# A change to a kernel

A Trainium2 kernel in raw Bass. Each change is traced through the code before it is run; then its result is given, and at the end why.

## The inputs

The reference program's inputs, by name, type and shape:

~~~text
x: float32 [8, 128, 128]
cond_8: float32 [8, 8]
L0_cond_W_base: float32 [128, 128]
L0_cond_b_base: float32 [128]
L0_cond_As: float32 [8, 16, 128]
L0_cond_Bs: float32 [8, 128, 16]
L0_ffn_router_w: float32 [8, 128]
L0_ffn_w1: float32 [8, 512, 128]
L0_ffn_b1: float32 [8, 512]
L0_ffn_w2: float32 [8, 128, 512]
L0_ffn_b2: float32 [8, 128]
L1_cond_W_up: float32 [8, 256, 128]
L1_cond_b_up: float32 [8, 256]
L1_cond_W_gate: float32 [8, 256, 128]
L1_cond_b_gate: float32 [8, 256]
L1_cond_W_down: float32 [8, 128, 256]
L1_cond_b_down: float32 [8, 128]
L1_ffn_Wg: float32 [128, 8]
L1_ffn_W1: float32 [8, 128, 512]
L1_ffn_b1: float32 [8, 512]
L1_ffn_W2: float32 [8, 512, 128]
L1_ffn_b2: float32 [8, 128]
~~~

## The kernel

This version passes the check below. Parts that the changes do not touch are left out, as marked.

~~~python
from contextlib import ExitStack
import numpy as np
import concourse.bass as bass
from concourse import mybir
P = 128
T, C = 1024, 128
NC = T // P
E = 8
R = 16
F = 512
NF = F // P
FW = F + NF
H = 256
K = 2
LORA_SCALE = 32.0 / R
RING = 4
WB_RING = 4
NB = K * T // P
NPAIR = NB + E - 1
CAP = 256
NH = CAP // P
ROW = C + E
SPARSE = 7
SPREADS = 4
PLANES = 5
DENSE = E - SPARSE
NJ = P // E
DIGITS = [2.0 ** -(5 + 4 * s) for s in range(6)]
STEPS = len(DIGITS)
NEG = -3.0e38
# ... lines 31 to 33 left out
I16 = mybir.dt.int16
U32 = mybir.dt.uint32
ALU = mybir.AluOpType
ACT = mybir.ActivationFunctionType
AX = mybir.AxisListType
_WIDTHS = [("ident", P), ("tri", P), ("iota", P), ("rev", E), ("pcol", K), ("lt", NC * E), ("le", E),
# ... lines 40 to 44 left out
CONSTS = _n
BO, RT, CR, WB, LA, BB = 0, P, P + E, P + 2 * E, 2 * P + 2 * E, 3 * P + 2 * E
FIRST = BB + 1
B2R, C2R, CNR = 0, E * C, 2 * E * C
ROWS = CNR + NC * E
WU, WG, WD, BU, BG, BD = 0, H, 2 * H, 3 * H, 3 * H + 2, 3 * H + 4
CW = 3 * H + 5
# ... lines 52 to 54 left out
    def put(name, v):
        a, b = _AT[name]
        t[:, a:b] = v
# ... lines 58 to 78 left out
def adaln_moe(nc, xT, x, first, second, rows, w1, w2, cond_w, gate_w, v1, c1, v2, consts, out):
    with ExitStack() as ctx:
        def sb(name, shape, dt=F32):
            return ctx.enter_context(nc.sbuf_tensor(name, shape, dt))
        def sem(name):
            return ctx.enter_context(nc.semaphore(name))
        rows0 = nc.dram_tensor("rows0", (T, C), F32).ap()
        rows1 = nc.dram_tensor("rows1", (T, ROW), F32).ap()
        picked = nc.dram_tensor("picked", (K * T, C), F32).ap()
        plane = [nc.dram_tensor(f"plane{e}", (T, C), F32).ap() for e in range(PLANES)]
        bank = [ctx.enter_context(nc.psum_tensor(f"bank{i}", [P, 512], F32)) for i in range(8)]
        xT_sb = sb("xT_sb", [P, T])
        x_sb = sb("x_sb", [P, NC, C])
        first_sb = sb("first_sb", [P, FIRST])
        bT_sb = first_sb[:, BO:BO + E * R]
        rt_sb = first_sb[:, RT:RT + E]
# ... lines 95 to 111 left out
        def const(name):
            a, b = _AT[name]
            return cst[:, a:b]
        tri = sb("tri", [P, P], BF16)
        iota = sb("iota", [P, P], BF16)
# ... lines 117 to 123 left out
        bsc = sb("bsc", [P, T])
        w_eff = sb("w_eff", [P, T])
# ... lines 126 to 150 left out
        sidx = sb("sidx", [P, NB], I32)
        gidx = sb("gidx", [P, NB], I32)
        shifted = sb("shifted", [P, NC, E])
        expd = sb("expd", [P, NC, E])
        zsum = sb("zsum", [P, NC])
        dif2 = sb("dif2", [P, NC])
        scrap = sb("scrap", [P, 1])
        wt = sb("wt", [P, K, NC])
        den = sb("den", [P, NC])
        den2 = sb("den2", [P, NC])
# ... lines 161 to 163 left out
        y0 = sb("y0", [P, 3 * NC, C])
        yt = sb("yt", [P, 2, C])
        got = sb("got", [P, K, NC, C])
        xa = bsc[:].rearrange("p (c d) -> p c d", c=NC)
# ... lines 168 to 176 left out
        spread1h = [spread_lo[:, 0:T], spread_lo[:, T:2 * T], spread_hi[:, 0:T], spread_hi[:, T:2 * T]]
        thirds = w2_sb[:, 3 * T:3 * T + SPREADS * 3 * C // 2].bitcast(BF16).rearrange("p (n k d) -> p n k d", n=SPREADS, k=3)
        left = w2_sb[:, T:T + SPREADS * C].rearrange("p (n d) -> p n d", n=SPREADS)
        idx1f = sb("idx1f", [P, SPREADS])
        part = [(w1_sb, w2_sb)[e // 4][:, T * (e % 4):T * (e % 4) + T] for e in range(PLANES)]
        x1 = c_tok
        carg = sb("carg", [1, NC, E])
        cmax = sb("cmax", [1, NC])
        cexp = sb("cexp", [1, NC], I32)
        x1T = sb("x1T", [P, 2, P])
        su = sb("su", [P, 2, 2, P])
        hid = sb("hid", [P, 2, 2, P])
        dT = w_eff
        row = sb("row", [P, NC, ROW])
        sc = sb("sc", [P, NC, E])
        th = got[:, 0].rearrange("p c d -> p (c d)")
        scT = got[:, 1].rearrange("p c d -> p (c d)")
        reached = bsc[:].bitcast(BF16)[:, 0:T]
        count = sb("count", [P, 1])
        coarse_n = sb("coarse_n", [P, 2, NC])
# ... lines 197 to 205 left out
        SHARE = 2 * CAP
# ... lines 207 to 229 left out
        dve = sem("dve_steps")
# ... lines 231 to 234 left out
        bsc_ready, w_summed, w_eff_ready, cols_ready = (sem(n) for n in (
            "bsc_ready", "w_summed", "w_eff_ready", "cols_ready"))
# ... lines 237 to 239 left out
        projected, c_tok_ready, rows0_written = sem("projected"), sem("c_tok_ready"), sem("rows0_written")
        mask_ready, prefix, onehots, slots = (sem(n) for n in ("mask_ready", "prefix", "onehots", "slots"))
        idx_ready, exi_ready, shift_ready, exp_ready = (sem(n) for n in (
            "idx_ready", "exi_ready", "shift_ready", "exp_ready"))
        held_in, held_ready, sidx_ready, pairm_ready, y0_cleared, yt_ready = (sem(n) for n in (
            "held_in", "held_ready", "sidx_ready", "pairm_ready", "y0_cleared", "yt_ready"))
        gathered = [sem(f"gathered_{q}") for q in range(RING)]
        x_turned, xsT_ready, w1_now_ready, h_ready, hT_ready, y_ready, y_kept, scattered, xa_ready = (
            sem(n) for n in ("x_turned", "xsT_ready", "w1_now_ready", "h_ready", "hT_ready",
                             "y_ready", "y_kept", "scattered", "xa_ready"))
        PIECES = [(0, 1), (1, 2), (2, 4), (4, NC)]
        got_in = [sem(f"got_in_{h}") for h in range(len(PIECES))]
        x1_ready, x1_turned, x1T_ready, upgate, silu_ready, hid_ready, down, dT_ready = (sem(n) for n in (
            "x1_ready", "x1_turned", "x1T_ready", "upgate", "silu_ready", "hid_ready", "down", "dT_ready"))
        d_turned, row_ready, logits1, tanh_ready, scT_ready, s_turned, sc_ready, rows1_written = (sem(n) for n in (
            "d_turned", "row_ready", "logits1", "tanh_ready", "scT_ready", "s_turned", "sc_ready", "rows1_written"))
        enough_ready, counted, tau_ready, tau_spread, gteq_ready, prefix1, onehot1, slots1, idx1_ready = (sem(n) for n in (
# ... lines 257 to 267 left out
        yd_kept = sem("yd_kept")
        iota_ready, spread_ready, summed = sem("iota_ready"), sem("spread_ready"), sem("summed")
        W1_EARLY, W2_EARLY = 5, 4
        GATHERS_AHEAD = SPARSE
        SCATTERS = NH * SPARSE - SPREADS
        SUM_BANKS = (5, 3)
        CHUNKS = T // CAP
        HEAD = DENSE * CHUNKS
        UNITS = HEAD + SPARSE
        unit = [(True, SPARSE + d // CHUNKS, d % CHUNKS) for d in range(HEAD)] + [(False, e, 0) for e in range(SPARSE)]
        UP_BANKS = (2, 4, 5, 3)
        SCORE_BANKS = (0, 7)
        def y_bank(n, h):
            return 6 + n % 2 if n < HEAD else (6, 7, 1)[(NH * (n - HEAD) + h) % 3]
        TOK_PIECES = [(0, 4), (4, 6), (6, NC)]
        def rows0_of(c0, c1_):
            return rows0.rearrange("(p c) d -> p c d", p=P)[:, c0:c1_]
        def picked_of(k, c0, c1_):
            return picked.rearrange("(k p c) d -> k p c d", k=K, c=NC)[k, :, c0:c1_]
        block = ctx.enter_context(nc.Block())
        @block.sync
        def _(sp):
            def load(dst, src, s):
                sp.dma_start(dst, src).then_inc(s, 16)
            load(first_sb[:], first, in_first)
            load(xT_sb[:], xT, in_xT)
# ... lines 294 to 299 left out
            for g, (c0, c1_) in enumerate(TOK_PIECES[:-1]):
                sp.wait_ge(c_tok_ready, g + 1)
                load(rows0_of(c0, c1_), c_tok[:, c0:c1_], rows0_written)
            def load_cond(b):
                e = sp.value_load(cexp[0:1, b:b + 1], min_val=0, max_val=E - 1)
                load(cw_sb[:, b], cond_w[bass.ds(e, 1)].rearrange("o p w -> (o p) w"), in_cw)
            load(w1_sb[:, W1H:], w1[:, W1H:], in_w1_late)
            load(gw_sb[:], gate_w, in_gw)
            load(c1_sb[:], c1, in_gw)
            sp.wait_ge(x_turned, 3)
            load(w2_sb[:, W2H:], w2[:, W2H:], in_w2_late)
            sp.wait_ge(cexp_ready, 1)
            for e in range(E):
                sp.wait_ge(x_turned, 2 * e + 1)
                load_cond(e)
                sp.wait_ge(x_turned, 2 * e + 2)
                load(v1_sb[:, e], v1[:, e * F:(e + 1) * F], in_v)
                load(v2_sb[:, e].rearrange("p f c -> p (f c)"), v2[:, e * NF * C:(e + 1) * NF * C], in_v)
            load(x_sb[:], x.rearrange("(c p) d -> p c d", p=P), in_x)
            load(c2b_sb[:].rearrange("p e c -> p (e c)"), rows[:, C2R:C2R + E * C].to_broadcast([P, E * C]), in_c2b)
            sp.wait_ge(scattered, NB * 16)
            for h, (c0, c1_) in enumerate(PIECES):
                load(got[:, 0, c0:c1_], picked_of(0, c0, c1_), got_in[h])
            sp.wait_ge(x1_ready, NC)
            sp.wait_ge(zero_ready, 1)
            for e in range(PLANES):
                load(plane[e].rearrange("(p r) d -> p (r d)", p=P), zero, zeroed)
            sp.wait_ge(row_ready, NC)
            sp.wait_ge(sc_ready, 2)
            load(rows1.rearrange("(p c) d -> p c d", p=P), row[:], rows1_written)
            for e in range(PLANES):
                sp.wait_ge(added[e], 16 * min(NH, SCATTERS - NH * e))
                load(part[e], plane[e].rearrange("(p c) d -> p (c d)", p=P), part_in[e])
            for g in range(2):
                sp.wait_ge(out_ready, g + 1)
                load(out.rearrange("(c p) d -> p c d", p=P)[:, 4 * g:4 * g + 4], x1[:, 4 * g:4 * g + 4], out_done)
            sp.wait_ge(out_done, 32)
        @block.gpsimd
        def _(pool):
            pool.memset(y0[:, 0:NB], 0.0).then_inc(y0_cleared, 1)
            pool.wait_ge(idx_ready, 1)
            pool.wait_ge(rows0_written, 16 * len(TOK_PIECES))
            def rows_at(idx, i):
                return bass.IndirectOffsetOnAxis(ap=idx[:, i:i + 1].bitcast(U32), axis=0)
            def gather(b):
                if b >= RING:
                    pool.wait_ge(x_turned, b - RING + 1)
                pool.indirect_dma_start(out=xs[:, b % RING], out_offset=None, in_=rows0,
                                        in_offset=rows_at(gidx, b)).then_inc(gathered[b % RING], 16)
            def scatter(b):
                pool.wait_ge(y_kept, min(b + E, NPAIR))
                pool.indirect_dma_start(out=picked, out_offset=rows_at(sidx, b), in_=y0[:, b],
                                        in_offset=None).then_inc(scattered, 16)
            for b in range(1, NB):
                gather(b)
            pool.wait_ge(sidx_ready, 1)
            for b in range(NB):
                scatter(b)
            pool.wait_ge(got_in[0], 32)
            pool.memset(zero, 0.0).then_inc(zero_ready, 1)
            pool.iota(iota_t, [[1, NC], [NC, P]], base=0, channel_multiplier=0,
                      allow_small_or_imprecise_dtypes=True).then_inc(iota_ready, 1)
            def gather1(e):
                pool.wait_ge(idx1_ready, e + 1)
                for h in range(NH):
                    i = e * NH + h
                    pool.indirect_dma_start(out=xg[:, i], out_offset=None, in_=rows1,
                                            in_offset=rows_at(idx1, i)).then_inc(gathered1[e], 16)
            def add(e):
                for h in range(min(NH, SCATTERS - NH * e)):
                    pool.wait_ge(y1_kept, NH * e + h + 1)
                    i = e * NH + h
                    pool.indirect_dma_start(out=plane[e], out_offset=rows_at(idx1, i), in_=y1[:, e % Y1_RING, h],
                                            in_offset=None).then_inc(added[e], 16)
            pool.wait_ge(hlf1h_ready, 1)
            pool.tensor_tensor(hlfv[:, :, :, 1], hlf1h[:].rearrange("p (c e) h -> p c e h", e=E),
                               const("cval").unsqueeze(2).unsqueeze(3).to_broadcast([P, NC, E, NH]), ALU.mult).then_inc(hlfv_ready[1], 1)
            pool.wait_ge(rows1_written, 16)
            for e in range(GATHERS_AHEAD):
                gather1(e)
            pool.wait_ge(zeroed, 16 * PLANES)
            for e in range(PLANES):
                add(e)
# ... lines 383 to 385 left out
        def _(pe):
            ident = const("ident")
            def keep_warm(out_bank, n):
                for _ in range(n):
                    pe.matmul(out_bank[:], ones[:], ones[:].unsqueeze(1).to_broadcast([P, 4, P]), start=True, stop=True)
            pe.wait_ge(consts_ready, 1)
            keep_warm(bank[7], 6)
            pe.wait_ge(in_first, 16)
            pe.matmul(bank[0][:, 0:E], bT_sb, rt_sb, start=True, stop=True).then_inc(m1_ready, 1)
            keep_warm(bank[7], 1)
            rt_all = rt_sb.unsqueeze(1).to_broadcast([P, NC, E])
            pe.matmul(bank[1][:, 0:NC * E], wb_sb, rt_all, start=True, stop=False)
            pe.wait_ge(m1s_ready, 1)
            pe.matmul(bank[1][:, 0:NC * E], a_sb, m1s[:].rearrange("p b e -> p (b e)"), start=False, stop=True)
            pe.matmul(bank[1][:, NC * E:2 * NC * E], bb_sb.to_broadcast([P, P]), rt_all, start=True, stop=True).then_inc(g_ready, 1)
            keep_warm(bank[7], 3)
            pe.wait_ge(in_xT, 16)
# ... lines 403 to 409 left out
            def sum_weights(g):
                pe.wait_ge(bsc_ready, 4 * g + 4)
                pe.matmul(bank[2 + g][:], a_sb, bsc[:, 512 * g:512 * g + 512], start=False, stop=True).then_inc(w_summed, 1)
            def project(g):
                c0, c1_ = TOK_PIECES[g]
                pe.wait_ge(w_eff_ready, c0 // 4 + 1)
                for c in range(c0, c1_):
                    mm = pe.matmul(bank[(5, 6, 4)[g]][:, P * (c - c0):P * (c - c0) + P], xT_sb[:, P * c:P * c + P],
                                   w_eff[:, P * c:P * c + P], start=True, stop=True)
                mm.then_inc(projected, 1)
            def running_counts(out_ap, m, width, last=True):
                pe.matmul(out_ap[:, 0:NC * width], tri[:], m[:, 0:NC * width], start=True, stop=False)
                for d in range(1, NC):
                    pe.matmul(out_ap[:, d * width:NC * width], ones[:], m[:, 0:(NC - d) * width],
                              start=False, stop=last and d == NC - 1)
# ... lines 425 to 444 left out
            def pick_first():
                pe.wait_ge(c_tok_ready, len(TOK_PIECES))
                for n, k in enumerate((1, 0)):
                    pe.wait_ge(pick0_ready[k], 1)
                    for c in range(NC):
                        mm = pe.matmul(bank[4][:, 0:P], c_tok[:, c], pick0[k][:, c],
                                       start=(n == 0 and c == 0), stop=(n == K - 1 and c == NC - 1))
                mm.then_inc(x_turned, 1)
            pick_first()
            keep_warm(bank[3], 2)
            def turn_x(b):
                pe.wait_ge(gathered[b % RING], 16 * ((b - 1) // RING) + 16)
                if b >= 2:
                    pe.wait_ge(xsT_ready, b - 1)
                pe.transpose(bank[b % 2][:, 0:P], xs[:, b % RING], ident).then_inc(x_turned, 1)
            expert = {0: 0}
            def load_expert(j):
                expert[j] = pe.value_load(exi[0:1, j:j + 1], min_val=max(0, j - NB + 1), max_val=min(j, E - 1))
            def up(j):
                if j:
                    pe.wait_ge(w1_now_ready, j)
                else:
                    pe.wait_ge(in_w1, 16)
                pe.wait_ge(xsT_ready, min(j, NB - 1) + 1)
                if j >= 2:
                    pe.wait_ge(hT_ready, j - 1)
# ... lines 471 to 476 left out
            def down0(j):
                e = expert[j]
                pe.wait_ge(hT_ready, j + 1)
                if j >= 2:
                    pe.wait_ge(yt_ready, j - 1)
                for f in range(NF):
                    mm = pe.matmul(bank[6 + j % 2][:, 0:C], hT[:, j % 2, P * f:P * f + P],
                                   w2_sb[:, bass.ds(e * (NF * C) + f * C, C)], start=(f == 0), stop=(f == NF - 1))
                mm.then_inc(y_ready, 1)
# ... lines 486 to 495 left out
                if j == 2:
                    pe.wait_ge(in_w2, 16)
                if j == 2 + W2_EARLY:
                    pe.wait_ge(in_w2_late, 16)
                if 0 <= j - 2 < NPAIR:
                    down0(j - 2)
            keep_warm(bank[0], 26)
            pe.wait_ge(in_cw, 16 * NC)
            def turn_x1(b):
                pe.wait_ge(x1_ready, b + 1)
                if b >= 1:
                    pe.wait_ge(x1T_ready, b)
                pe.transpose(bank[0][:, 0:P], x1[:, b], ident).then_inc(x1_turned, 1)
            def up_gate(b):
                pe.wait_ge(x1T_ready, b + 1)
                if b >= 2:
                    pe.wait_ge(hid_ready, b - 1)
                for m in range(4):
                    mm = pe.matmul(bank[2 + b % 2][:, P * m:P * m + P], cw_sb[:, b, P * m:P * m + P], x1T[:, b % 2],
                                   start=True, stop=True)
                mm.then_inc(upgate, 1)
            def down1(b):
                pe.wait_ge(hid_ready, b + 1)
                if b >= 2:
                    pe.wait_ge(dT_ready, b - 1)
                for h in range(2):
                    mm = pe.matmul(bank[4 + b % 2][:, 0:P], cw_sb[:, b, WD + P * h:WD + P * h + P],
                                   hid[:, b % 2, h], start=(h == 0), stop=(h == 1))
                mm.then_inc(down, 1)
            def turn_d(b):
                pe.wait_ge(dT_ready, b + 1)
                if b >= 2:
                    pe.wait_ge(tanh_ready, b - 1)
                pe.matmul(bank[(7, 1)[b % 2]][:, 0:P], gw_sb[:], dT[:, P * b:P * b + P],
                          start=True, stop=True).then_inc(logits1, 1)
                if b >= 1:
                    pe.wait_ge(row_ready, b)
                pe.transpose(bank[6][:, 0:P], dT[:, P * b:P * b + P], ident).then_inc(d_turned, 1)
# ... lines 534 to 562 left out
            def turn_scores(g):
                for c in range(4 * g, 4 * g + 4):
                    pe.wait_ge(scT_ready, c + 1)
                    mm = pe.transpose(bank[SCORE_BANKS[g]][:, P * (c % 4):P * (c % 4) + P], scT[:, P * c:P * c + P], ident)
                mm.then_inc(s_turned, 1)
            def count_experts(s):
                pe.wait_ge(enough_ready, s + 1)
                if s == 0:
                    for i in range(2):
                        mm = pe.matmul(bank[1][:, 0:1], same[:], coarse_enough[:, i:i + 1], start=(i == 0), stop=(i == 1))
                else:
                    mm = pe.matmul(bank[1][:, 0:1], same[:], enough[:], start=True, stop=True)
                mm.then_inc(counted, 1)
            def spread_tau():
                pe.wait_ge(tau_ready, 1)
                pe.transpose(bank[0][:, 0:P], tau[:].to_broadcast([P, P]), ident).then_inc(tau_spread, 1)
            def count_ahead():
                pe.wait_ge(gteq_ready, 1)
                gt_out, at_out = bank[1][:, P:P + NC * E], bank[0][:, P:P + NC * E]
                running_counts(gt_out, gteq[:, 0], E)
                for d in range(NC):
                    pe.matmul(at_out, ones[:], gteq[:, 0, d * E:(d + 1) * E].unsqueeze(1).to_broadcast([P, NC, E]),
                              start=(d == 0), stop=False)
                for d in range(1, NC):
                    pe.matmul(at_out[:, d * E:NC * E], ones[:], gteq[:, 1, 0:(NC - d) * E], start=False, stop=False)
                pe.matmul(at_out, tri[:], gteq[:, 1], start=False, stop=True).then_inc(prefix1, 1)
            def find_slots(e):
                pe.wait_ge(onehot1, e + 1)
                if e == 0:
                    for hlfv_part in hlfv_ready:
                        pe.wait_ge(hlfv_part, 1)
                else:
                    pe.wait_ge(idx1_ready, e)
                for c in range(NC):
                    mm = pe.matmul(bank[1][:, 0:2 * NH], one1[:, e % 2, :, c],
                                   hlfv[:, c, e].rearrange("p v h -> p (v h)"), start=(c == 0), stop=(c == NC - 1))
                mm.then_inc(slots1, 1)
            def turn_xg(e):
                pe.wait_ge(gathered1[e], 16 * NH)
                if e >= 1:
                    pe.wait_ge(xgT_ready, e)
                for h in range(NH):
                    mm = pe.transpose(bank[0][:, P * h:P * h + P], xg[:, e * NH + h, 0:C], ident)
                mm.then_inc(xg_turned, 1)
# ... lines 607 to 625 left out
            def spread_out():
                for n in range(SPREADS):
                    pe.wait_ge(spread_ready, n + 1)
                    pe.wait_ge(last_third, n + 1)
                    for c in range(NC):
                        for k in range(3):
                            mm = pe.matmul(bank[SUM_BANKS[c // 4]][:, P * (c % 4):P * (c % 4) + P],
                                           spread1h[n][:, P * c:P * c + P], thirds[:, n, k],
                                           start=(n == 0 and c % 4 == 0 and k == 0),
                                           stop=(n == SPREADS - 1 and c % 4 == 3 and k == 2))
                        if n == SPREADS - 1 and c % 4 == 3:
                            mm.then_inc(summed, 1)
# ... lines 638 to 692 left out
        def _(act):
# ... lines 694 to 696 left out
            for c in range(NC):
                act.activation(bsc[:, C * c:C * c + C], b_sb[:], ACT.Identity, scale=cr2[:, c:c + 1]).then_inc(bsc_ready, 1)
            act.wait_ge(in_const, 16)
            act.activation(cols0, const("iota").unsqueeze(2).to_broadcast([P, P, K * NC]), ACT.Copy).then_inc(cols_ready, 1)
            for g in range(2):
                act.wait_ge(w_summed, g + 1)
                act.activation(w_eff[:, 512 * g:512 * g + 512], bank[2 + g][:], ACT.Copy).then_inc(w_eff_ready, 1)
            def take_c(g):
                c0, c1_ = TOK_PIECES[g]
                act.wait_ge(projected, g + 1)
                act.activation(c_tok[:, c0:c1_].rearrange("p c d -> p (c d)"), bank[(5, 6, 4)[g]][:, 0:C * (c1_ - c0)],
                               ACT.Copy).then_inc(c_tok_ready, 1)
            take_c(0)
            act.wait_ge(blk1h_ready, 1)
            for k in range(K):
                ins = act.activation(blkv[:, NC * k:NC * k + NC, 0], blk1h[:, NC * k:NC * k + NC], ACT.Identity,
                                     scale=const("pcol")[:, k:k + 1])
            ins.then_inc(blkv_ready[0], 1)
            take_c(1)
            take_c(2)
            act.wait_ge(c_tok_ready, len(TOK_PIECES))
            c0, c1_ = TOK_PIECES[-1]
            act.dma_start(rows0_of(c0, c1_), c_tok[:, c0:c1_]).then_inc(rows0_written, 16)
            act.wait_ge(shift_ready, 1)
            act.activation(expd[:], shifted[:], ACT.Exp).then_inc(exp_ready, 1)
            act.activation(den[:], dif2[:], ACT.Exp).then_inc(exp_ready, 1)
            act.activation(scrap[:], bb_sb, ACT.Silu)
            act.activation(cols1, const("iota").unsqueeze(2).to_broadcast([P, P, K * NC]), ACT.Copy).then_inc(cols_ready, 1)
            def take_x(b):
                act.wait_ge(x_turned, b + 1)
                act.activation(xsT[:, P * b:P * b + P], bank[b % 2 if b else 4][:, 0:P], ACT.Identity, bias=bb_sb).then_inc(xsT_ready, 1)
            def take_h(j):
                act.wait_ge(h_ready, j + 1)
                if j >= 2:
                    act.wait_ge(y_ready, j - 1)
                w1_of = w1_now[:, j % WB_RING] if j else w1_sb[:, 0:FW]
                for f in range(NF):
                    ins = act.activation(hT[:, j % 2, P * f:P * f + P], bank[2 + j % 2][:, P * f:P * f + P], ACT.Relu,
                                         bias=w1_of[:, F + f:F + f + 1])
                ins.then_inc(hT_ready, 1)
            for j in range(NPAIR + 1):
                if j < NB:
                    take_x(j)
                if 0 <= j - 1 < NPAIR:
                    take_h(j - 1)
            act.wait_ge(scattered, NB * 16)
            for h, (c0, c1_) in enumerate(PIECES):
                act.dma_start(got[:, 1, c0:c1_], picked_of(1, c0, c1_)).then_inc(got_in[h], 16)
            def take_x1(b):
                act.wait_ge(x1_turned, b + 1)
                if b >= 2:
                    act.wait_ge(upgate, b - 1)
                act.activation(x1T[:, b % 2], bank[0][:, 0:P], ACT.Copy).then_inc(x1T_ready, 1)
            def silu(b):
                act.wait_ge(upgate, b + 1)
                if b >= 2:
                    act.wait_ge(hid_ready, b - 1)
                for h in range(2):
                    ins = act.activation(su[:, b % 2, h], bank[2 + b % 2][:, P * h:P * h + P], ACT.Silu,
                                         bias=cw_sb[:, b, BU + h:BU + h + 1])
                ins.then_inc(silu_ready, 1)
            def take_d(b):
                act.wait_ge(down, b + 1)
                act.activation(dT[:, P * b:P * b + P], bank[4 + b % 2][:, 0:P], ACT.Identity,
                               bias=cw_sb[:, b, BD:BD + 1]).then_inc(dT_ready, 1)
            def take_row(b):
                act.wait_ge(d_turned, b + 1)
                act.activation(row[:, b, 0:C], bank[6][:, 0:P], ACT.Copy).then_inc(row_ready, 1)
            def squash(b):
                act.wait_ge(logits1, b + 1)
                act.activation(th[:, P * b:P * b + P], bank[(7, 1)[b % 2]][:, 0:P], ACT.Tanh, scale=0.5).then_inc(tanh_ready, 1)
            for b in range(NC + 3):
                if b < NC:
# ... lines 770 to 779 left out
            def take_scores(g):
                act.wait_ge(s_turned, g + 1)
                first_of_each = bank[SCORE_BANKS[g]][:].rearrange("p (c e j) -> p c e j", c=4, j=NJ)[:, :, :, 0]
                act.activation(sc[:, 4 * g:4 * g + 4], first_of_each, ACT.Copy)
                act.activation(row[:, 4 * g:4 * g + 4, C:ROW], first_of_each, ACT.Copy).then_inc(sc_ready, 1)
            def take_xg(e):
                act.wait_ge(xg_turned, e + 1)
                if e >= 2:
                    act.wait_ge(h1_ready, 2 * (HEAD + e - 1))
                act.activation(xgT[:, e % 2], bank[0][:, 0:CAP], ACT.Copy).then_inc(xgT_ready, 1)
            def gelu(n, h):
                e = unit[n][1]
                if n >= 2:
                    act.wait_ge(y1_sent, NH * (n - 1))
                act.wait_ge(h1_ready, 2 * n + h + 1)
                for f in range(2):
                    fc = 2 * h + f
                    act.activation(h1T[:, n % 2, fc], bank[UP_BANKS[(2 * n + h) % 4]][:, CAP * f:CAP * f + CAP],
                                   ACT.Gelu, bias=c1_sb[:, e * NF + fc:e * NF + fc + 1]).then_inc(h1T_ready, 1)
            def take_yd(n):
                _, e, q = unit[n]
                act.wait_ge(y1_sent, NH * n + NH)
                act.activation(yd[:, e - SPARSE, NH * q:NH * q + NH], bank[6 + n % 2][:, 0:NH * C], ACT.Copy).then_inc(yd_kept, 1)
            def count_signs(s):
                act.wait_ge(below_ready, s - 1)
                act.activation(reached[:, 0:SHARE], rest[:, 0:SHARE], ACT.Sign, bias=below[:], scale=-1.0,
                               accum_out=signs[:]).then_inc(signs_counted, 1)
# ... lines 807 to 840 left out
            def y1_of(n):
                e, h = (SCATTERS + n) // NH, (SCATTERS + n) % NH
                return y1[:, e % Y1_RING, h]
# ... lines 844 to 851 left out
        def _(v):
            done = [0]
            def link(ins):
                done[0] = done[0] + 1
                ins.then_inc(dve, 1)
                v.wait_ge(dve, done[0])
            def bc(ap, dim, n):
                return ap.unsqueeze(dim).to_broadcast([*ap.shape[:dim], n, *ap.shape[dim:]])
            def int_sum(out_ap, in_ap):
                with nc.allow_low_precision(reason="integers, exact in float32"):
                    return v.tensor_reduce(out_ap, in_ap, AX.X, ALU.add)
# ... lines 863 to 876 left out
            v.tensor_copy(iota[:], const("iota"))
# ... lines 878 to 912 left out
            def pick_block(k):
                v.tensor_tensor(pick0[k], bc(const("iota"), 1, NC), bc(posk[:, NC * k:NC * k + NC], 2, P),
                                ALU.is_equal).then_inc(pick0_ready[k], 1)
            pick_block(1)
            v.wait_ge(slots, 1)
            int_sum(sidx[:], bank[1][:, 0:2 * NB].rearrange("p (v b) -> p b v", v=2)).then_inc(sidx_ready, 1)
            v.wait_ge(sidx_ready, 1)
            v.tensor_scalar(gidx[:], sidx[:], T - 1, None, ALU.bitwise_and).then_inc(idx_ready, 1)
            pick_block(0)
            link(v.tensor_copy(cinc[:], bank[0][:, 0:E]))
            link(v.tensor_scalar(cl[:], cinc[:], float(K * T - 1), None, ALU.min))
            link(v.tensor_scalar(cb[:], cl[:], 7, None, ALU.logical_shift_right))
            link(v.tensor_tensor(passed[:], cb[:], const("iota")[:, 0:E], ALU.add))
            link(v.tensor_tensor(pairc[:], bc(passed[:], 1, NPAIR), bc(const("iota")[:, 0:NPAIR], 2, E), ALU.is_lt))
# ... lines 927 to 929 left out
            def load_expert(j):
                expert[j] = v.value_load(exi[0:1, j:j + 1], min_val=max(0, j - NB + 1), max_val=min(j, E - 1))
            def take_w1(j):
                e = expert[j]
                if j == W1_EARLY:
                    v.wait_ge(in_w1_late, 16)
                if j >= WB_RING:
                    v.wait_ge(hT_ready, j - WB_RING + 1)
                v.tensor_copy(w1_now[:, j % WB_RING], w1_sb[:, bass.ds(e * FW, FW)]).then_inc(w1_now_ready, 1)
# ... lines 939 to 946 left out
            link(v.tensor_reduce(paire[:], pairc[:], AX.X, ALU.add))
            v.tensor_tensor(pairm[:], paire[:], pairx[:], ALU.is_equal).then_inc(pairm_ready, 1)
            def keep(j):
                e = expert[j]
                v.wait_ge(y_ready, j + 1)
                v.tensor_tensor(yt[:, j % 2], bank[6 + j % 2][:, 0:C], b2_sb[:, bass.ds(e * C, C)],
                                ALU.add).then_inc(yt_ready, 1)
                v.wait_ge(yt_ready, j + 1)
                if j:
                    v.wait_ge(y_kept, j)
                at_b = y0[:, bass.ds(j - e, 1)].rearrange("p o c -> p (o c)")
                v.scalar_tensor_tensor(at_b, yt[:, j % 2], pairm[:, j:j + 1], at_b, ALU.mult, ALU.add).then_inc(y_kept, 1)
            v.wait_ge(in_b2, 16)
            v.wait_ge(y0_cleared, 1)
            v.wait_ge(pairm_ready, 1)
            for j in range(NPAIR):
                n = j + WB_RING - 1
                if n < NPAIR:
                    take_w1(n)
                if n + 1 < NPAIR:
                    load_expert(n + 1)
                keep(j)
            v.wait_ge(exp_ready, 2)
            link(v.tensor_reduce(zsum[:], expd[:], AX.X, ALU.add))
            link(v.scalar_tensor_tensor(den2[:], zsum[:], 1e-9, den[:], ALU.mult, ALU.add))
            link(v.tensor_scalar(den2[:], den2[:], 1.0, None, ALU.add))
            link(v.reciprocal(wt[:, 0], den2[:]))
            link(v.tensor_tensor(wt[:, 1], wt[:, 0], den[:], ALU.mult))
            v.wait_ge(in_x, 16)
            def add_first(c):
                for h, (c0, c1_) in enumerate(PIECES):
                    if c == c0:
                        v.wait_ge(got_in[h], 32)
                v.scalar_tensor_tensor(xa[:, c], got[:, 0, c], wt[:, 0, c:c + 1], x_sb[:, c], ALU.mult, ALU.add).then_inc(xa_ready, 1)
            def add_second(c):
                v.wait_ge(xa_ready, c + 1)
                v.scalar_tensor_tensor(x1[:, c], got[:, 1, c], wt[:, 1, c:c + 1], xa[:, c], ALU.mult, ALU.add).then_inc(x1_ready, 1)
            def gate_up(b):
                v.wait_ge(silu_ready, b + 1)
                if b >= 2:
                    v.wait_ge(down, b - 1)
                for h in range(2):
                    ins = v.scalar_tensor_tensor(hid[:, b % 2, h], bank[2 + b % 2][:, P * (2 + h):P * (3 + h)],
                                                 cw_sb[:, b, BG + h:BG + h + 1], su[:, b % 2, h], ALU.add, ALU.mult)
                ins.then_inc(hid_ready, 1)
            def score_batch(b):
                v.wait_ge(tanh_ready, b + 1)
                now = scT[:, P * b:P * b + P]
                v.tensor_scalar(now, th[:, P * b:P * b + P], 1.0, 0.5, ALU.add, ALU.mult).then_inc(scT_ready, 1)
                v.wait_ge(scT_ready, b + 1)
                for i in range(2):
                    v.tensor_scalar(reached[:, P * i:P * i + P], now, const("coarse")[:, i:i + 1], None, ALU.is_ge, ALU.add,
                                    accum_out=coarse_n[:, i, b:b + 1]).then_inc(dve, 1)
                done[0] += 2
                if b == NC - 1:
                    v.wait_ge(dve, done[0])
            v.wait_ge(in_cw, 16 * NC)
            add_first(0)
            add_second(0)
            add_first(1)
            add_second(1)
            for b in range(NC):
                for c in {0: (2,), 1: (3,), 2: (4, 5), 3: (6, 7)}.get(b, ()):
                    add_first(c)
                    add_second(c)
                gate_up(b)
                if b >= 2:
                    score_batch(b - 2)
            for b in range(NC - 2, NC):
                score_batch(b)
            steps = const("steps")
            link(v.tensor_reduce(coarse_sum[:], coarse_n[:], AX.X, ALU.add))
# ... lines 1019 to 1025 left out
            for s in range(2, STEPS):
# ... lines 1027 to 1031 left out
                v.tensor_scalar(reached[:, SHARE:T], rest[:, SHARE:T], below[:], None, ALU.is_lt, ALU.add,
                                accum_out=count[:]).then_inc(dve, 1)
                if s == 2:
                    v.tensor_scalar(found[:], bank[1][:, 0:1], -DIGITS[s - 1], None, ALU.mult).then_inc(dve, 1)
                else:
                    v.scalar_tensor_tensor(found[:], bank[1][:, 0:1], -DIGITS[s - 1], found[:], ALU.mult, ALU.add).then_inc(dve, 1)
                done[0] += 2
                v.wait_ge(dve, done[0])
                v.wait_ge(signs_counted, s - 1)
                v.scalar_tensor_tensor(enough[:], count[:], -2.0, signs[:], ALU.mult, ALU.is_le).then_inc(enough_ready, 1)
# ... lines 1042 to 1053 left out
            ins = v.tensor_tensor(at, sc[:], bc(tau_all, 1, NC), ALU.is_equal)
            ins.then_inc(gteq_ready, 1)
            v.wait_ge(gteq_ready, 1)
            link(v.tensor_tensor(pg_[:], gt, at, ALU.add))
# ... lines 1058 to 1067 left out
            def place(e):
                if e >= 2:
                    v.wait_ge(slots1, e - 1)
                v.tensor_tensor(one1[:, e % 2], cols1[:, :, 0:NC], bc(loc1[:, e], 1, P),
                                ALU.is_equal).then_inc(onehot1, 1)
            def index(e):
                v.wait_ge(slots1, e + 1)
                int_sum(idx1[:, NH * e:NH * e + NH],
                        bank[1][:, 0:2 * NH].rearrange("p (v h) -> p h v", v=2)).then_inc(idx1_ready, 1)
            def spread_rows():
                v.wait_ge(idx1_ready, SPARSE)
                v.wait_ge(iota_ready, 1)
                link(v.tensor_copy(idx1f[:], idx1[:, SCATTERS:NH * SPARSE]))
                for n in range(SPREADS):
                    v.tensor_scalar(spread1h[n], iota_t, idx1f[:, n:n + 1], None, ALU.is_equal).then_inc(spread_ready, 1)
            def gated_bias(e):
                v.wait_ge(gathered1[e], 16 * NH)
                if e >= 2:
                    v.wait_ge(y1_kept, NH * (e - 1))
                for h in range(NH):
                    v.tensor_scalar(gb[:, e % 2, h], c2b_sb[:, e], xg[:, e * NH + h, C + e:C + e + 1], None,
                                    ALU.mult).then_inc(gb_ready, 1)
            def score(e, h):
                if Y1_RING <= e:
                    v.wait_ge(added[e - Y1_RING], 16 * NH)
                v.wait_ge(gb_ready, NH * e + h + 1)
                v.wait_ge(y1_sent, NH * (HEAD + e) + h + 1)
                v.scalar_tensor_tensor(y1[:, e % Y1_RING, h], bank[y_bank(HEAD + e, h)][:, C * h:C * h + C],
                                       xg[:, e * NH + h, C + e:C + e + 1], gb[:, e % 2, h], ALU.mult,
                                       ALU.add).then_inc(y1_kept, 1)
            def thirds_of(e):
                for n in range(NH * e - SCATTERS, NH * e - SCATTERS + NH):
                    v.wait_ge(first_third, n + 1)
                    v.tensor_tensor(left[:, n], y1[:, e % Y1_RING, n % NH], thirds[:, n, 0], ALU.subtract).then_inc(first_left, 1)
                for n in range(NH * e - SCATTERS, NH * e - SCATTERS + NH):
                    v.wait_ge(second_third, n + 1)
                    v.tensor_tensor(thirds[:, n, 2], left[:, n], thirds[:, n, 1], ALU.subtract).then_inc(last_third, 1)
            acc = x1[:].rearrange("p c d -> p (c d)")
            def take_part(e):
                v.wait_ge(part_in[e], 16)
                link(v.tensor_tensor(acc, acc, part[e], ALU.add))
            def add_dense(d, c, src):
                return v.scalar_tensor_tensor(x1[:, c], src, wd[:, c, d:d + 1], x1[:, c], ALU.mult, ALU.add)
            def take_dense(d, chunks):
                c0, c1_ = NH * chunks[0], NH * chunks[-1] + NH
                v.wait_ge(yd_kept, CHUNKS * d + chunks[-1] + 1)
                now = yd[:, d, c0:c1_]
                link(v.tensor_tensor(now, now, bc(c2b_sb[:, SPARSE + d], 1, c1_ - c0), ALU.add))
                for c in range(c0, c1_):
                    ins = add_dense(d, c, yd[:, d, c])
                link(ins)
# ... lines 1119 to 1145 left out
def kernel(x, cond_8, L0_cond_W_base, L0_cond_b_base, L0_cond_As, L0_cond_Bs, L0_ffn_router_w, L0_ffn_w1,
# ... lines 1147 to 1158 left out
        a(L1_cond_b_down).reshape(E, P, 1)], axis=2)
# ... lines 1160 to 1181 left out
    for name in ("xT", "x", "first", "second", "rows", "w1", "w2", "cond_w", "gate_w", "v1", "c1", "v2", "consts"):
# ... lines 1183 to 1185 left out
        args.append(nc.dram_tensor(f"in_{name}", v.shape, mybir.dt.from_np(v.dtype), kind="ExternalInput").ap())
    args.append(nc.dram_tensor("out_x", (T, C), F32, kind="ExternalOutput").ap())
# ... lines 1188 to 1191 left out
~~~

## The check

Each version is built for the chip and then run in the instruction-level simulator with its race detector on. The run must end, and the outputs must be finite and agree with the reference within bounds. A version can fail by a data race, a semaphore race, a deadlock, NaN or inf, wrong values, a read of memory that it has not written, or a refusal by the build. The simulator fills memory that was never written with NaN and refuses most reads of bytes that still belong to an earlier tile. The race detector takes semaphore waits and drains, with what follows from them, as order. Queue order serves between TensorE's matmuls and transposes, except in the row-tile case below; on another engine it does not order a compute instruction's write after an earlier compute instruction's read, whatever the distance. It also counts as data races, when nothing orders them, two engines on one PSUM bank and 32-partition quadrant, reads included; two matmuls from different row tiles of one tiling mode into one bank and quadrant; and two Pool instructions in which different Q7 cores both read or both write the same 16 partitions, the cores being counted from each operand's start partition. A wait on an engine's compute instruction covers its earlier compute instructions. Most reads of SBUF or PSUM bytes last written under another tensor's name are refused, padding included.

## Change 1, to the kernel above

~~~diff
--- before.py
+++ after.py
@@ -17,6 +17,8 @@
 WB_RING = 4
 NB = K * T // P
 NPAIR = NB + E - 1
+TAIL = 2
+SENT = NB - TAIL
 CAP = 256
 NH = CAP // P
 ROW = C + E
@@ -85,6 +87,7 @@
         rows0 = nc.dram_tensor("rows0", (T, C), F32).ap()
         rows1 = nc.dram_tensor("rows1", (T, ROW), F32).ap()
         picked = nc.dram_tensor("picked", (K * T, C), F32).ap()
+        wtab = nc.dram_tensor("wtab", (K * T, 1), F32).ap()
         plane = [nc.dram_tensor(f"plane{e}", (T, C), F32).ap() for e in range(PLANES)]
         bank = [ctx.enter_context(nc.psum_tensor(f"bank{i}", [P, 512], F32)) for i in range(8)]
         xT_sb = sb("xT_sb", [P, T])
@@ -180,6 +183,11 @@
         idx1f = sb("idx1f", [P, SPREADS])
         part = [(w1_sb, w2_sb)[e // 4][:, T * (e % 4):T * (e % 4) + T] for e in range(PLANES)]
         x1 = c_tok
+        iota0 = bsc[:, 0:T // 2].bitcast(I16)
+        row = sb("row", [P, NC, ROW])
+        tail1h = [w_eff[:], row[:].rearrange("p c r -> p (c r)")[:, 0:T]]
+        tail_t = sb("tail_t", [P, TAIL])
+        gate = sb("gate", [P, TAIL])
         carg = sb("carg", [1, NC, E])
         cmax = sb("cmax", [1, NC])
         cexp = sb("cexp", [1, NC], I32)
@@ -187,7 +195,6 @@
         su = sb("su", [P, 2, 2, P])
         hid = sb("hid", [P, 2, 2, P])
         dT = w_eff
-        row = sb("row", [P, NC, ROW])
         sc = sb("sc", [P, NC, E])
         th = got[:, 0].rearrange("p c d -> p (c d)")
         scT = got[:, 1].rearrange("p c d -> p (c d)")
@@ -247,6 +254,10 @@
         x_turned, xsT_ready, w1_now_ready, h_ready, hT_ready, y_ready, y_kept, scattered, xa_ready = (
             sem(n) for n in ("x_turned", "xsT_ready", "w1_now_ready", "h_ready", "hT_ready",
                              "y_ready", "y_kept", "scattered", "xa_ready"))
+        iota0_ready, wt_ready, wtab_written, tail_t_ready, gate_in = (sem(n) for n in (
+            "iota0_ready", "wt_ready", "wtab_written", "tail_t_ready", "gate_in"))
+        tail_zeroed, tail1h_ready, tail_kept, tail_spread, xp_ready = (sem(n) for n in (
+            "tail_zeroed", "tail1h_ready", "tail_kept", "tail_spread", "xp_ready"))
         PIECES = [(0, 1), (1, 2), (2, 4), (4, NC)]
         got_in = [sem(f"got_in_{h}") for h in range(len(PIECES))]
         x1_ready, x1_turned, x1T_ready, upgate, silu_ready, hid_ready, down, dT_ready = (sem(n) for n in (
@@ -271,6 +282,7 @@
         GATHERS_AHEAD = SPARSE
         SCATTERS = NH * SPARSE - SPREADS
         SUM_BANKS = (5, 3)
+        TAIL_BANKS = (4, 5)
         CHUNKS = T // CAP
         HEAD = DENSE * CHUNKS
         UNITS = HEAD + SPARSE
@@ -311,13 +323,17 @@
             sp.wait_ge(cexp_ready, 1)
             for e in range(E):
                 sp.wait_ge(x_turned, 2 * e + 1)
+                if e == 2:
+                    sp.wait_ge(wt_ready, 1)
+                    load(wtab.rearrange("(k p c) o -> p k (c o)", k=K, p=P), wt[:], wtab_written)
                 load_cond(e)
                 sp.wait_ge(x_turned, 2 * e + 2)
                 load(v1_sb[:, e], v1[:, e * F:(e + 1) * F], in_v)
                 load(v2_sb[:, e].rearrange("p f c -> p (f c)"), v2[:, e * NF * C:(e + 1) * NF * C], in_v)
             load(x_sb[:], x.rearrange("(c p) d -> p c d", p=P), in_x)
             load(c2b_sb[:].rearrange("p e c -> p (e c)"), rows[:, C2R:C2R + E * C].to_broadcast([P, E * C]), in_c2b)
-            sp.wait_ge(scattered, NB * 16)
+            sp.wait_ge(tail_zeroed, TAIL * 16)
+            sp.wait_ge(scattered, SENT * 16)
             for h, (c0, c1_) in enumerate(PIECES):
                 load(got[:, 0, c0:c1_], picked_of(0, c0, c1_), got_in[h])
             sp.wait_ge(x1_ready, NC)
@@ -350,15 +366,36 @@
                 pool.wait_ge(y_kept, min(b + E, NPAIR))
                 pool.indirect_dma_start(out=picked, out_offset=rows_at(sidx, b), in_=y0[:, b],
                                         in_offset=None).then_inc(scattered, 16)
-            for b in range(1, NB):
+            def zero_tail(b):
+                pool.indirect_dma_start(out=picked, out_offset=rows_at(sidx, b), in_=y0[:, b],
+                                        in_offset=None).then_inc(tail_zeroed, 16)
+            for b in range(1, RING + 1):
+                gather(b)
+            pool.wait_ge(w_summed, 2)
+            pool.iota(iota0, [[1, NC], [NC, P]], base=0, channel_multiplier=0,
+                      allow_small_or_imprecise_dtypes=True).then_inc(iota0_ready, 1)
+            for b in range(RING + 1, 2 * RING):
                 gather(b)
             pool.wait_ge(sidx_ready, 1)
-            for b in range(NB):
+            pool.wait_ge(y0_cleared, 1)
+            for b in range(SENT, NB):
+                zero_tail(b)
+            for b in range(2 * RING, NB):
+                gather(b)
+            pool.wait_ge(wtab_written, 16)
+            for n in range(TAIL):
+                pool.indirect_dma_start(out=gate[:, n:n + 1], out_offset=None, in_=wtab,
+                                        in_offset=rows_at(sidx, SENT + n)).then_inc(gate_in, 16)
+            for b in range(SENT):
                 scatter(b)
             pool.wait_ge(got_in[0], 32)
             pool.memset(zero, 0.0).then_inc(zero_ready, 1)
             pool.iota(iota_t, [[1, NC], [NC, P]], base=0, channel_multiplier=0,
                       allow_small_or_imprecise_dtypes=True).then_inc(iota_ready, 1)
+            for b in range(NC - 1):
+                pool.wait_ge(tanh_ready, b + 1)
+                pool.tensor_scalar(scT[:, P * b:P * b + P], th[:, P * b:P * b + P], 1.0, 0.5, ALU.add,
+                                   ALU.mult).then_inc(scT_ready, 1)
             def gather1(e):
                 pool.wait_ge(idx1_ready, e + 1)
                 for h in range(NH):
@@ -499,7 +536,19 @@
                     pe.wait_ge(in_w2_late, 16)
                 if 0 <= j - 2 < NPAIR:
                     down0(j - 2)
-            keep_warm(bank[0], 26)
+            def spread_tail(n, g):
+                pe.wait_ge(tail1h_ready, n + 1)
+                pe.wait_ge(tail_kept, n + 1)
+                for c in range(4 * g, 4 * g + 4):
+                    mm = pe.matmul(bank[TAIL_BANKS[g]][:, P * (c % 4):P * (c % 4) + P], tail1h[n][:, P * c:P * c + P],
+                                   y0[:, SENT + n], start=(n == 0 and c % 4 == 0), stop=(n == TAIL - 1 and c % 4 == 3))
+                if n == TAIL - 1:
+                    mm.then_inc(tail_spread, 1)
+            spread_tail(0, 0)
+            keep_warm(bank[0], 1)
+            spread_tail(1, 0)
+            spread_tail(0, 1)
+            spread_tail(1, 1)
             pe.wait_ge(in_cw, 16 * NC)
             def turn_x1(b):
                 pe.wait_ge(x1_ready, b + 1)
@@ -516,6 +565,8 @@
                 mm.then_inc(upgate, 1)
             def down1(b):
                 pe.wait_ge(hid_ready, b + 1)
+                if b < 2:
+                    pe.wait_ge(xp_ready, b + 1)
                 if b >= 2:
                     pe.wait_ge(dT_ready, b - 1)
                 for h in range(2):
@@ -739,7 +790,8 @@
                     take_x(j)
                 if 0 <= j - 1 < NPAIR:
                     take_h(j - 1)
-            act.wait_ge(scattered, NB * 16)
+            act.wait_ge(tail_zeroed, TAIL * 16)
+            act.wait_ge(scattered, SENT * 16)
             for h, (c0, c1_) in enumerate(PIECES):
                 act.dma_start(got[:, 1, c0:c1_], picked_of(1, c0, c1_)).then_inc(got_in[h], 16)
             def take_x1(b):
@@ -956,6 +1008,26 @@
                     v.wait_ge(y_kept, j)
                 at_b = y0[:, bass.ds(j - e, 1)].rearrange("p o c -> p (o c)")
                 v.scalar_tensor_tensor(at_b, yt[:, j % 2], pairm[:, j:j + 1], at_b, ALU.mult, ALU.add).then_inc(y_kept, 1)
+            def weights():
+                v.wait_ge(exp_ready, 2)
+                link(v.tensor_reduce(zsum[:], expd[:], AX.X, ALU.add))
+                link(v.scalar_tensor_tensor(den2[:], zsum[:], 1e-9, den[:], ALU.mult, ALU.add))
+                link(v.tensor_scalar(den2[:], den2[:], 1.0, None, ALU.add))
+                link(v.reciprocal(wt[:, 0], den2[:]))
+                v.tensor_tensor(wt[:, 1], wt[:, 0], den[:], ALU.mult).then_inc(wt_ready, 1)
+            def tail_onehot(n, g):
+                v.wait_ge(tail_t_ready, 1)
+                v.wait_ge(iota0_ready, 1)
+                if n == 0:
+                    v.wait_ge(projected, len(TOK_PIECES))
+                ins = v.tensor_scalar(tail1h[n][:, 512 * g:512 * g + 512], iota0[:, 512 * g:512 * g + 512],
+                                      tail_t[:, n:n + 1], None, ALU.is_equal)
+                if g:
+                    ins.then_inc(tail1h_ready, 1)
+            def gate_tail(n):
+                v.wait_ge(gate_in, 16 * TAIL)
+                v.wait_ge(y_kept, min(SENT + n + E, NPAIR))
+                v.tensor_scalar(y0[:, SENT + n], y0[:, SENT + n], gate[:, n:n + 1], None, ALU.mult).then_inc(tail_kept, 1)
             v.wait_ge(in_b2, 16)
             v.wait_ge(y0_cleared, 1)
             v.wait_ge(pairm_ready, 1)
@@ -965,19 +1037,28 @@
                     take_w1(n)
                 if n + 1 < NPAIR:
                     load_expert(n + 1)
+                if j == SENT:
+                    v.wait_ge(tail_zeroed, 16 * TAIL)
                 keep(j)
-            v.wait_ge(exp_ready, 2)
-            link(v.tensor_reduce(zsum[:], expd[:], AX.X, ALU.add))
-            link(v.scalar_tensor_tensor(den2[:], zsum[:], 1e-9, den[:], ALU.mult, ALU.add))
-            link(v.tensor_scalar(den2[:], den2[:], 1.0, None, ALU.add))
-            link(v.reciprocal(wt[:, 0], den2[:]))
-            link(v.tensor_tensor(wt[:, 1], wt[:, 0], den[:], ALU.mult))
+                if j == 2:
+                    weights()
+                if j == 3:
+                    v.tensor_copy(tail_t[:], gidx[:, SENT:NB]).then_inc(tail_t_ready, 1)
+                if 8 <= j < 8 + 2 * TAIL:
+                    tail_onehot((j - 8) // 2, j % 2)
+                if j + 1 >= min(SENT + E, NPAIR):
+                    gate_tail(j + 1 - SENT - E)
             v.wait_ge(in_x, 16)
+            def add_tail(g):
+                v.wait_ge(tail_spread, g + 1)
+                v.tensor_tensor(xa[:, 4 * g:4 * g + 4].rearrange("p c d -> p (c d)"), bank[TAIL_BANKS[g]][:],
+                                x_sb[:, 4 * g:4 * g + 4].rearrange("p c d -> p (c d)"), ALU.add).then_inc(xp_ready, 1)
+                v.wait_ge(xp_ready, g + 1)
             def add_first(c):
                 for h, (c0, c1_) in enumerate(PIECES):
                     if c == c0:
                         v.wait_ge(got_in[h], 32)
-                v.scalar_tensor_tensor(xa[:, c], got[:, 0, c], wt[:, 0, c:c + 1], x_sb[:, c], ALU.mult, ALU.add).then_inc(xa_ready, 1)
+                v.scalar_tensor_tensor(xa[:, c], got[:, 0, c], wt[:, 0, c:c + 1], xa[:, c], ALU.mult, ALU.add).then_inc(xa_ready, 1)
             def add_second(c):
                 v.wait_ge(xa_ready, c + 1)
                 v.scalar_tensor_tensor(x1[:, c], got[:, 1, c], wt[:, 1, c:c + 1], xa[:, c], ALU.mult, ALU.add).then_inc(x1_ready, 1)
@@ -990,10 +1071,13 @@
                                                  cw_sb[:, b, BG + h:BG + h + 1], su[:, b % 2, h], ALU.add, ALU.mult)
                 ins.then_inc(hid_ready, 1)
             def score_batch(b):
-                v.wait_ge(tanh_ready, b + 1)
                 now = scT[:, P * b:P * b + P]
-                v.tensor_scalar(now, th[:, P * b:P * b + P], 1.0, 0.5, ALU.add, ALU.mult).then_inc(scT_ready, 1)
+                if b == NC - 1:
+                    v.wait_ge(tanh_ready, b + 1)
+                    v.tensor_scalar(now, th[:, P * b:P * b + P], 1.0, 0.5, ALU.add, ALU.mult).then_inc(scT_ready, 1)
                 v.wait_ge(scT_ready, b + 1)
+                if b:
+                    v.wait_ge(dve, done[0])
                 for i in range(2):
                     v.tensor_scalar(reached[:, P * i:P * i + P], now, const("coarse")[:, i:i + 1], None, ALU.is_ge, ALU.add,
                                     accum_out=coarse_n[:, i, b:b + 1]).then_inc(dve, 1)
@@ -1001,6 +1085,8 @@
                 if b == NC - 1:
                     v.wait_ge(dve, done[0])
             v.wait_ge(in_cw, 16 * NC)
+            v.wait_ge(wt_ready, 1)
+            add_tail(0)
             add_first(0)
             add_second(0)
             add_first(1)
@@ -1009,6 +1095,8 @@
                 for c in {0: (2,), 1: (3,), 2: (4, 5), 3: (6, 7)}.get(b, ()):
                     add_first(c)
                     add_second(c)
+                if b == 0:
+                    add_tail(1)
                 gate_up(b)
                 if b >= 2:
                     score_batch(b - 2)
~~~

### Trace

1. The hunks, in order.
- `TAIL = 2`, `SENT = 14` (NB = 16, NPAIR = 23).
- New DRAM table `wtab` [2048, 1].
- `iota0` is an I16 view of `bsc[:, 0:512]`. `row` moves up. `tail1h` = [`w_eff`, flat `row` columns 0:1024]. New `tail_t` and `gate`, [128, 2].
- Ten new semaphores. `TAIL_BANKS = (4, 5)`.
- SP stores `wt` to `wtab` at e == 2. The `got` loads wait on `tail_zeroed` 32 and `scattered` 224.
- Pool gains `zero_tail`, the iota into `iota0` and two `gate` gathers. It makes 14 scatters and scores batches 0 to 6.
- PE gains `spread_tail` into banks 4 and 5. `down1` waits on `xp_ready`.
- ACT takes the same new waits as SP.
- DVE gains `weights`, `tail_onehot`, `gate_tail` and `add_tail`. `add_first` reads `xa`. `score_batch` is split.

2. Does `gate_tail` fire with valid indices? The condition is `j + 1 >= min(22, 23) = 22`. j = 21 gives n = 0 and waits `y_kept` min(22, 23) = 22. j = 22 gives n = 1 and waits min(23, 23) = 23. Both counts are reached by the `keep(j)` just issued. Keep 22 writes block 22 − e with `min_val=max(0, j - NB + 1)` = 7, so block 15 only. It does not touch block 14, which PE may then be reading.

3. Does `zero_tail` race with `keep`? It reads `y0[:, 14]` and `y0[:, 15]` after `pool.wait_ge(y0_cleared, 1)` and `sidx_ready`. `keep(j)` writes block j − e ≤ j, so blocks 14 and 15 are first reachable at j = 14. That trip is guarded by `v.wait_ge(tail_zeroed, 16 * TAIL)`. All 16 blocks of `picked` are still written, 14 by scatter and 2 as zeros. SP and ACT wait on the full counts, 32 and 224.

4. Is there a cycle through `wt_ready`?
- SP at e = 2 needs `x_turned` 5 and `wt_ready`.
- `weights()` follows keep(2), which needs `y_ready` 3. PE waits `in_w2` and, at j = 6, `in_w2_late`; the late load is issued ahead of the SP loop.
- `exp_ready` 2 is issued on ACT before any `take_x`.
- Pool waits `wtab_written` only after gather(15) and `zero_tail`, so `x_turned` and keep(14) do not depend on it.
- `w_summed` 2 is reached before `project`, so the Pool wait is met early.
No cycle forms here.

5. The bytes of `bsc`. `pool.wait_ge(w_summed, 2)` puts the iota after PE's last printed read of `bsc`. The view is 512 fp32, or 1024 I16, matching the 8 × 128 pattern. The values c + 8p reach 1023 and match the `(p c)` row order of `rows0`. `tail_onehot` reads it after `iota0_ready`. `add_tail(0)` overwrites those bytes through `xa` after `tail_spread` 1. That follows `spread_tail(1, 0)`, which waited `tail1h_ready` 2, the last reader.

6. The one-hots.
- j = 8, 9, 10, 11 give (n, g) = (0,0), (0,1), (1,0), (1,1).
- `w_eff` is overwritten after `projected` 3.
- `take_d` later rewrites it after `down`, which PE issues behind all `spread_tail` matmuls.
- `take_row` writes `row` after `d_turned`, likewise behind them.
- `tail_t` is written at j = 3 under `tail_t_ready`.

7. The gate values. `wtab` row k·1024 + p·8 + c holds `wt[p, k, c]`, the same `(k p c)` order as `picked_of`. `sidx` therefore indexes both alike. The store's last dimension is 8 contiguous floats. `gate_tail` waits for the full `gate_in` 32.

8. Accumulation in banks 4 and 5.
- Per bank, only the matmul with n = 0 and c % 4 = 0 has `start`.
- The Trainium skill, "PSUM — Partial Sum Buffer", states that such a matmul clears the bits of the whole bank on the written quadrants. Later matmuls overwrite where the bit is clear and add where it is set.
- So n = 0 overwrites four column groups and n = 1 adds to them. `keep_warm` targets bank 0 and leaves these bits alone.
- Bank 4's earlier reader `take_x(0)` is covered by `xsT_ready`.
- Bank 5's earlier reader `take_c(0)` is covered by `c_tok_ready` in `pick_first`.
- `up1` and part of the PE loop are left out and are not judged.

9. Do `down1` writes collide with `add_tail`? `down1(0)` writes bank 4 after `xp_ready` 1, and `down1(1)` writes bank 5 after `xp_ready` 2. `add_tail(1)` comes before `gate_up(0)` and needs only `tail_spread` 2, which PE issues before `turn_x1(0)`. Chunk 4's `add_first` comes at b = 2, after `xp_ready` 2.

10. Pool's writes of `scT`, which is `got[:, 1]`.
- Batch b overwrites chunk b, last read by `add_second(b)`.
- The chain is `x1_ready` b+1, `turn_x1`, `up_gate`, `down1`, `turn_d`, `squash`, then `tanh_ready` b+1, so the write follows the read.
- Operands are SBUF and start at partition 0, so each core keeps its own 16 partitions.
- `reached` rewrites are now separated by `v.wait_ge(dve, done[0])`.
- The first `reached` write lands on `xa` chunk 0. It follows `scT_ready` 1, hence `x1_ready` 1.

11. The semaphore `scT_ready` now has two incrementers, Pool for b = 0 to 6 and DVE for b = 7. Is DVE's increment ordered behind Pool's?
- `score_batch(6)` runs `v.wait_ge(scT_ready, 7)` before `score_batch(7)` is issued. At that point only Pool's seven increments can meet it.
- DVE's increment therefore always follows them and takes the count to 8.
- PE's `pe.wait_ge(scT_ready, c + 1)` for c ≤ 6 is met by Pool's (c+1)-th increment on every schedule, and the wait for 8 only by DVE's.
- If PE arrives late, the value is already higher, and the increments still arrive in one fixed order.
The suspicion closes on the wait at b = 6.

12. The waits that went with the removed block.
- `link` on `wt[:, 1]` is replaced by `wt_ready`, which DVE waits on before `add_tail(0)`.
- `v.wait_ge(tanh_ready, b + 1)` on DVE is now implied through `scT_ready`.
- With fewer scatters, `pool.memset(zero, ...)` still follows `got_in[0]` 32. That no longer implies `y_kept` 23, since scatter(13) waits only min(21, 23) = 21.
- The definitions of `zero` and `iota_t` are left out. If either aliases `y0` blocks 14 or 15, or a buffer still used by keeps 21 and 22, the order is lost. The printed lines do not show this.
- SP's `got` loads write a buffer of their own name, and its plane writes follow `x1_ready` 8.

13. Weighing. No printed line yields a fault: indices, banks, accumulation flags and counts agree. The riskiest new printed accesses are the two-engine increments of `scT_ready`, closed by `v.wait_ge(scT_ready, b + 1)` at b = 6, and the `zero_tail` read of `y0`, closed by `v.wait_ge(tail_zeroed, 16 * TAIL)`. What remains open is the weaker order before Pool's memset of `zero` and its iota into `iota_t`, whose buffers are not printed. The forecast is a pass.

Verdict before the run: it passes the check (chance of passing: 62 in 100).

### Result

The version passed the check. It also gave the right result on a Trainium2 chip.

## Why change 1 passed

A near version failed with a data race:

~~~text
RaceCondition: Single-core race (core 0)
WRITE(bsc) without proper synchronization with prior op WRITE(bsc) which is DVE instruction #161, but this WRITE is only synchronized with DVE instructions through #157.
[cut]
~~~

From that version to this one:

~~~diff
--- before.py
+++ after.py
@@ -1077,4 +1077,6 @@
                     v.tensor_scalar(now, th[:, P * b:P * b + P], 1.0, 0.5, ALU.add, ALU.mult).then_inc(scT_ready, 1)
                 v.wait_ge(scT_ready, b + 1)
+                if b:
+                    v.wait_ge(dve, done[0])
                 for i in range(2):
                     v.tensor_scalar(reached[:, P * i:P * i + P], now, const("coarse")[:, i:i + 1], None, ALU.is_ge, ALU.add,
~~~

The weak place is `score_batch`. Every batch rewrites `reached[:, P * i:P * i + P]`, a view of `bsc`, on DVE. Before the change, `v.wait_ge(scT_ready, b + 1)` waited on DVE's own `tensor_scalar`. By the check's rule, a wait on an engine's compute instruction covers its earlier compute instructions, so the previous batch's writes were covered. With batches 0 to 6 scored on Pool, that wait is met by Pool and no longer covers them. `if b: v.wait_ge(dve, done[0])` restores the order.

The near version lacks that line, and its message reports WRITE(bsc) after WRITE(bsc) by DVE #161, synchronized only through #157. The pair is likely batch 2 against batch 1. Batch 1 is still covered by the `xa_ready` waits in `add_second(6)` and `add_second(7)`, and no such wait stands before batch 2. The count fits: `add_first(7)` as #157, then `add_second(7)` and two `gate_up(3)` instructions, which makes batch 1's first write #161.

That queue order does not order two DVE writes comes from the message. The Trainium skill, "PSUM — Partial Sum Buffer", calls the VectorE queue strict FIFO, and its "VectorE: DVE Perf Modes" warns of a same-engine read after a write. The near version on a chip: not run.

The trace in hindsight. Step 10 decided it: "`reached` rewrites are now separated by `v.wait_ge(dve, done[0])`". It gave no batch numbers. Step 12, listing the waits lost with moved code, omitted that `v.wait_ge(scT_ready, b + 1)` stopped covering DVE's own earlier writes for batches 1 to 6. Step 13 ranked two other accesses above this one, although the near version failed here.

Steps 4, 5 and 8 rested partly on left-out lines of the PE loop and `up1`. Step 12 left open the unprinted `zero` and `iota_t`. The pass settles these for the race detector: the weaker order, `y_kept` 21 instead of 23, raised no race, and the values agreed.

To carry over. When an instruction moves to another engine but the wait on its semaphore stays behind, list the earlier same-engine accesses that this wait used to cover, scratch outputs such as `reached` included, and find the wait that orders each of them now.
